# A change to a kernel

A Trainium2 kernel in Tile. Each change is traced through the code before it is run; then its result is given, and at the end why.

## The inputs

From the reference program:

~~~python
kernel_name = 'mk_xattn_seq_d2_seqx_r2_c9be3d'
~~~

The reference program's inputs, by name, type and shape:

~~~text
x: float32 [8, 100, 512]
ctx_1024: float32 [8, 722, 512]
L0_xattn_wq: float32 [512, 512]
L0_xattn_bq: float32 [512]
L0_xattn_wk: float32 [512, 512]
L0_xattn_bk: float32 [512]
L0_xattn_wv: float32 [512, 512]
L0_xattn_bv: float32 [512]
L0_xattn_wo: float32 [512, 512]
L0_xattn_bo: float32 [512]
L0_xattn_ln1_g: float32 [512]
L0_xattn_ln1_b: float32 [512]
L0_xattn_ln2_g: float32 [512]
L0_xattn_ln2_b: float32 [512]
L0_xattn_w1: float32 [512, 2048]
L0_xattn_b1: float32 [2048]
L0_xattn_w2: float32 [2048, 512]
L0_xattn_b2: float32 [512]
L1_xattn_Wq: float32 [512, 1024]
L1_xattn_Wk: float32 [512, 1024]
L1_xattn_Wv: float32 [512, 1024]
L1_xattn_Wfc: float32 [1024, 512]
L1_xattn_gamma: float32 [512]
L1_xattn_beta: float32 [512]
~~~

## The kernel

This version passes the check below. Parts that the changes do not touch are left out, as marked.

~~~python
from contextlib import ExitStack
import concourse.bass as bass
# ... lines 3 to 8 stand in the diff
AF = mybir.ActivationFunctionType
ALU = mybir.AluOpType
AX = mybir.AxisListType
B, SQ, SK, E, FF = 8, 100, 722, 512, 2048
KC = E // 128
HALF = SK // 2
NCH = 6
ROWS = [128, 128, 128, 128, 128, SK - 640]
SQP = 112
TERMS = ((0, 0), (0, 1), (1, 0))
@with_exitstack
def xattn_kernel(
    ctx: ExitStack, tc: tile.TileContext,
    x, cx, wq, bq, wk, bk, wv, bv, wo, bo, g1, b1ln, g2, b2ln, w1, b1, w2, b2,
    Wq, Wk, Wv, Wfc, gamma, beta, out,
):
# ... lines 25 to 45 stand in the diff
        counters[name] = i + 1
# ... lines 47 to 53 stand in the diff
    bqc = cols(bq, KC, "bqc")
    bkc = cols(bk, KC, "bkc")
    bvc = cols(bv, KC, "bvc")
    def psum(shape=(128, 512)):
        return ps_p.tile(list(shape), F32, tag="pp", name="pp")
    def small(n=1, dt=F32, tag="sm"):
        return pool.tile([128, n], dt, tag=f"{tag}{n}", name=f"{tag}{n}", bufs=4)
    def pow2(s, inv, u, k, n):
        t = small(n, I32, "pa")
        nc.vector.tensor_single_scalar(t, u.bitcast(I32), 23, ALU.logical_shift_right)
        t2 = small(n, I32, "pb")
        nc.vector.tensor_scalar(t2, t, 1, None, ALU.add)
        nc.vector.tensor_single_scalar(t, t2, 1, ALU.logical_shift_right)
        nc.vector.tensor_scalar(t2, t, -1, 205 - k, ALU.mult, ALU.add)
        nc.vector.tensor_single_scalar(s.bitcast(I32), t2, 23, ALU.logical_shift_left)
        if inv is not None:
            nc.vector.tensor_scalar(t, t2, -1, 254, ALU.mult, ALU.add)
            nc.vector.tensor_single_scalar(inv.bitcast(I32), t, 23, ALU.logical_shift_left)
    def rsqrt(v, eps, n, p=128, scale=1.0):
        a = small(n, tag="ra")
        nc.vector.tensor_scalar(a[:p], v, eps, None, ALU.add)
        i = small(n, I32, "ri")
        nc.vector.tensor_single_scalar(i[:p], a[:p].bitcast(I32), 1, ALU.logical_shift_right)
        yi = small(n, I32, "ry")
        nc.vector.tensor_scalar(yi[:p], i[:p], -1, 0x5F3759DF, ALU.mult, ALU.add)
        nc.vector.tensor_scalar(a[:p], a[:p], -0.5, None, ALU.mult)
        y = yi.bitcast(F32)
        for it in range(3):
            t = small(n, tag="rt")
            nc.vector.tensor_tensor(t[:p], y[:p], y[:p], ALU.mult)
            nc.vector.tensor_tensor(t[:p], t[:p], a[:p], ALU.mult)
            y2 = small(n, tag="rz")
            nc.vector.scalar_tensor_tensor(y2[:p], t[:p], 1.5, y[:p], ALU.add, ALU.mult)
            y = y2
        if scale != 1.0:
            nc.vector.tensor_scalar(y[:p], y[:p], scale, None, ALU.mult)
        return y
    def colsum(src, n, p=128):
        ps = psum()
        nc.tensor.matmul(out=ps[:, :n], lhsT=ones[:p, :], rhs=src, start=True, stop=True)
        return ps[:, :n]
    def split(hi, lo, src):
# ... lines 96 to 165 stand in the diff
    W1S = dram.tile([FF // 128, 128, KC, 2, 128], F16, name="W1S")
    W2S = dram.tile([FF // 128, 128, 2, E], F16, name="W2S")
    WQS = dram.tile([8, 128, KC, 2, 128], F16, name="WQS")
    WFS = dram.tile([8, 128, 2, E], F16, name="WFS")
    X1 = dram.tile([B, SQ, E], F32, name="X1")
    X2 = dram.tile([B, SQ, E], F32, name="X2")
    def nat():
        return pool.tile([128, E], F32, tag="nat", name="nat", bufs=4)
# ... lines 174 to 182 stand in the diff
        return t
    ucol = const.tile([128, B], F32, name="ucol")
    ctxT = {}
# ... lines 186 to 192 stand in the diff
            for c in range(3 * g, 3 * g + 3):
                n = ROWS[c]
                t = nat()
                nc.sync.dma_start(out=t[:n], in_=cx[b, c * 128 : c * 128 + n, :])
                st = small(6, tag="st")
                nc.vector.bn_stats(st[:n], t[:n])
                nc.vector.bn_aggr(mv[:n, c, :], st[:n])
                ts.append(t)
            rs = rsqrt(mv[:, 3 * g : 3 * g + 3, 1], 1e-5, 3, scale=XS)
# ... lines 202 to 208 stand in the diff
            if g == 1:
                m2 = small(6, tag="m2")
                nc.vector.tensor_tensor(m2, mv[:, :, 0], mv[:, :, 0], ALU.mult)
                nc.vector.tensor_tensor(m2, m2, mv[:, :, 1], ALU.add)
                nc.vector.tensor_reduce(ucol[:, b : b + 1], m2, AX.X, ALU.max)
        return [(2.0, lambda g=g: group(g)) for g in range(2)]
    sc1 = const.tile([128, B], F32, name="sc1")
    isc1 = const.tile([128, B], F32, name="isc1")
    def ctx_scales():
        ps = colsum(ucol, B)
        u = small(B)
        nc.vector.tensor_scalar(u, ps, float(E), None, ALU.mult)
        pow2(sc1, isc1, u, 8, B)
# ... lines 222 to 233 stand in the diff
            m = (n + 15) // 16 * 16
            nc.sync.dma_start_transpose(T[:, :, c * 128 : c * 128 + m], h[:m])
        return [(0.7, lambda c=c: chunk(c)) for c in range(NCH)]
    Vt, KSt, QSt = {}, {}, {}
    def unit_of(u):
        return (0, u, 0) if u < B else (1, (u - B) // 2, (u - B) % 2)
    w1res = {}
    def proj_v(u):
        L, b, hf = unit_of(u)
        def chunk(c):
            if c == 0:
                Vt[u] = pool.tile([128, NCH, 1024], F16, tag="V", name="V")
# ... lines 246 to 261 left out
        L, b, hf = unit_of(u)
        if L == 0:
            q = pool.tile([128, 16, SQ], F16, tag="QS", name="QS")
# ... lines 265 to 269 left out
            q = pool.tile([128, 16, SQ], F16, tag="QS", name="QS").rearrange("p (t h) q -> p t h q", t=2)
# ... lines 271 to 277 left out
    def proj_k(u):
        L, b, hf = unit_of(u)
        kn = {}
        def piece(oc, j):
            w = w0["k"] if L == 0 else w1res["k", hf]
            T = ctxT[L, b]
            if j == 0:
                kn[oc] = pool.tile([128, 2, SK], F16, tag="KN", name="KN", bufs=2)
            K = kn[oc]
            ps = psum()
            sl = slice(j * HALF, (j + 1) * HALF)
            for i, (a, w_) in enumerate(TERMS):
                for kc in range(KC):
                    nc.tensor.matmul(
# ... lines 292 to 298 stand in the diff
                nc.scalar.copy(K[:, 0, sl], ps[:, :HALF])
                nc.vector.tensor_tensor(K[:, 1, sl], ps[:, :HALF], K[:, 0, sl], ALU.subtract)
            if j == 1:
                stack(oc)
        def stack(oc):
            K = kn[oc]
            if L == 0:
                KSt[u, oc] = KS = pool.tile([128, 4, SK], F16, tag="KS", name="KS", bufs=4)
# ... lines 307 to 311 left out
            else:
                if oc % 2 == 0:
                    KSt[u, oc // 2] = pool.tile([128, 4, SK], F16, tag="KS", name="KS", bufs=4)
                KS = KSt[u, oc // 2]
                for j in range(2):
                    for t in range(2):
                        nc.sync.dma_start(
                            out=KS[64 * t : 64 * t + 64, 2 * (oc % 2) + j, :], in_=K[64 * j : 64 * j + 64, t, :])
            if oc == 3:
# ... lines 321 to 327 stand in the diff
        KS, q = KSt[u, h // 4], QSt[u]
        for j in range(2):
            sl = slice(j * HALF, (j + 1) * HALF)
            if L == 0:
                nc.tensor.matmul(out=S[:SQ, j, :HALF], lhsT=q[:, h, :], rhs=KS[:, h % 4, sl], start=True, stop=True)
            else:
                for t in range(2):
                    nc.tensor.matmul(
# ... lines 336 to 347 stand in the diff
        p16 = ring("p16", P16)
        if h % 2 == 0:
            nc.vector.tensor_copy(p16[:SQ, 0, :SK], P)
        else:
# ... lines 352 to 356 left out
    def head_back(u, h, pt):
        L, b, hf = unit_of(u)
# ... lines 359 to 372 left out
        else:
            V = Vt[u].rearrange("p c (h t d) -> p c h t d", t=2, d=64)
# ... lines 375 to 380 left out
        if j == 7:
            finish_o(u, h // 8)
    def finish_o(u, g):
        L, b, hf = unit_of(u)
# ... lines 385 to 397 stand in the diff
    def to_T(src, dst, s=None):
        o = ring("ohl", OHL)
        if s is None:
            split(o[:SQ, :E], o[:SQ, E:], src)
        else:
            nc.vector.tensor_scalar(o[:SQ, :E], src, s, None, ALU.mult)
            nc.vector.scalar_tensor_tensor(o[:SQ, E:], src, s, o[:SQ, :E], ALU.mult, ALU.subtract)
# ... lines 405 to 411 stand in the diff
        n = KC * len(u_list)
        for k in range(n):
            w = wst().rearrange("p (t n) -> p t n", t=2)
            nc.sync.dma_start(out=w, in_=scr[k])
            OT = OTt[u_list[k // KC]]
# ... lines 417 to 422 left out
    invo = const.tile([128, 1], F32, name="invo")
    yT, hT, acc, x2T = {}, {}, {}, {}
    def mean_rs(src, eps, scale=1.0):
        st = small(6, tag="st")
        nc.vector.bn_stats(st[:SQ], src)
        mv = small(2, tag="mv")
        nc.vector.bn_aggr(mv[:SQ], st[:SQ])
        return mv, rsqrt(mv[:SQ, 1:2], eps, 1, SQ, scale)
    def post0(b):
        def fn():
            xb = xs()
            nc.sync.dma_start(out=xb, in_=x[b])
            nc.gpsimd.tensor_tensor(xb, xb, boB, ALU.add)
            ps = project_out([b], WOS)
            x1 = xs()
            nc.vector.scalar_tensor_tensor(x1, ps[:SQ], invo[:SQ], xb, ALU.mult, ALU.add)
# ... lines 439 to 448 stand in the diff
    def ffn(p):
        def norm(j):
            b = 2 * p + j
            acc[b] = a0 = xs()
            nc.sync.dma_start(out=a0, in_=X1[b])
            mv, rs = mean_rs(a0, 1e-5, XS)
# ... lines 455 to 466 stand in the diff
            for i, (a, w_) in enumerate(TERMS):
                for kc in range(KC):
# ... lines 469 to 506 stand in the diff
            ps = psum()
            for i, (a, w_) in enumerate(TERMS):
                for kc in range(KC):
# ... lines 510 to 524 stand in the diff
        def fn():
            xb = xs()
            nc.sync.dma_start(out=xb, in_=X2[b])
            ps = project_out([B + 2 * b, B + 2 * b + 1], WFS)
# ... lines 529 to 531 left out
            nc.vector.scalar_tensor_tensor(y, ps[:SQ], s[:SQ], xb, ALU.mult, ALU.add)
            mv, rs = mean_rs(y, 1e-6)
            nc.vector.tensor_scalar(y, y, mv[:SQ, 0:1], rs[:SQ], ALU.subtract, ALU.mult)
            nc.gpsimd.tensor_tensor(y, y, brow(gamma), ALU.mult)
# ... lines 536 to 687 stand in the diff
                for i, (a, w_) in enumerate(TERMS):
                    for kc in range(KC):
                        nc.tensor.matmul(
# ... lines 691 to 698 stand in the diff
    def merge(lists):
        items = []
        for li, (lo, l) in enumerate(lists):
            tot = sum(c for c, _ in l) or 1.0
            a = 0.0
            for c, f in l:
                items.append((lo + (1.0 - lo) * a / tot, li, lo, c, f))
                a += c
        items.sort(key=lambda t: (t[0], t[1]))
        return [(lo, c, f) for _, _, lo, c, f in items]
# ... lines 709 to 718 stand in the diff
    for u in range(NU):
        if u + 1 < NU:
            fill[u].append(proj_v(u + 1) + proj_k(u + 1))
        if u + 2 < B:
# ... lines 723 to 727 left out
    def after_heads(u, l):
        start[u, len(fill[u])] = 0.4 if u >= B else 0.25
        fill[u].append(l)
    for b in range(B):
        after_heads(b + 1, post0(b))
        after_heads(B + 2 * b + 1, [(0.1, lambda b=b: o_transposed(B + 2 * b))])
# ... lines 734 to 747 stand in the diff
        cut = [len(fs) * i // k for i in range(k + 1)]
        for i in range(k):
            fill[a + i].append(fs[cut[i] : cut[i + 1]])
    for b in range(B):
        fill[7 if b < 4 else 12].append(sig1_finish(b))
    LAG = 2
    pending = []
    for u in range(NU):
        nh = 16 if u < B else 8
        fl = merge([(start.get((u, i), 0.0), f) for i, f in enumerate(fill[u])])
        tot = sum(c for _, c, _ in fl) or 1.0
# ... lines 759 to 779 left out
def kernel(**inputs):
# ... lines 781 to 787 left out
    for name in _INS:
        a = _np.ascontiguousarray(inputs[name])
        arrays[f"in_{name}_dram"] = a
        args.append(nc.dram_tensor(f"in_{name}_dram", a.shape, _mybir.dt.from_np(a.dtype), kind="ExternalInput").ap())
    for i, (shape, dtype) in enumerate(_OUTS):
        dt = _mybir.dt.from_np(_np.dtype(dtype))
        args.append(nc.dram_tensor(f"out_{i}_dram", shape, dt, kind="ExternalOutput").ap())
# ... lines 795 to 799 left out
~~~

## The check

Each version is built for the chip and then run in the instruction-level simulator with its race detector on. The run must end, and the outputs must be finite and agree with the reference within bounds. A version can fail by a data race, a semaphore race, a deadlock, NaN or inf, wrong values, a read of memory that it has not written, or a refusal by the build. The simulator fills memory that was never written with NaN and refuses most reads of bytes that still belong to an earlier tile. Tile gives a tile its slot at its first write; tiles of one tag take their slots in the order in which the code first writes them, while other ready work may be reordered; a deadlock over slots is found when the kernel is built.

## Change 1, to the kernel above

~~~diff
--- before.py
+++ after.py
@@ -3,6 +3,7 @@
 import concourse.tile as tile
 from concourse import mybir
 from concourse._compat import with_exitstack
+from concourse.masks import make_identity
 F32 = mybir.dt.float32
 F16 = mybir.dt.float16
 I32 = mybir.dt.int32
@@ -25,21 +26,30 @@
     nc = tc.nc
     const = ctx.enter_context(tc.tile_pool(name="const", bufs=1))
     pool = ctx.enter_context(tc.tile_pool(name="work", bufs=2))
+    setup = ExitStack()
+    sp = setup.enter_context(tc.tile_pool(name="setup", bufs=1))
     dram = ctx.enter_context(tc.tile_pool(name="scratch", bufs=1, space=bass.MemoryType.DRAM))
     ps_s = ctx.enter_context(tc.tile_pool(name="ps_s", bufs=2, space=bass.MemoryType.PSUM))
-    ps_o = ctx.enter_context(tc.tile_pool(name="ps_o", bufs=2, space=bass.MemoryType.PSUM))
-    ps_p = ctx.enter_context(tc.tile_pool(name="ps_p", bufs=2, space=bass.MemoryType.PSUM))
+    ps_o = ctx.enter_context(tc.tile_pool(name="ps_o", bufs=1, space=bass.MemoryType.PSUM))
+    ps_p = ctx.enter_context(tc.tile_pool(name="ps_p", bufs=3, space=bass.MemoryType.PSUM))
     ones = const.tile([128, 128], F32, name="ones")
     nc.vector.memset(ones, 1.0)
-    def ptile(shape, name, dt=F16):
-        t = const.tile(shape, dt, name=name)
-        nc.gpsimd.memset(t, 0.0)
-        return t
-    hl5 = [ptile([128, 2 * E], f"hl5_{i}") for i in range(2)]
-    mvt = [ptile([128, NCH, 2], f"mv_{i}", F32) for i in range(2)]
-    P16 = [ptile([SQP, 2, 768], f"p16_{i}") for i in range(2)]
-    PT = [ptile([128, 12, 128], f"pt_{i}") for i in range(3)]
-    OHL = [ptile([SQP, 2 * E], f"ohl_{i}") for i in range(2)]
+    ident = const.tile([128, 128], F32, name="ident")
+    make_identity(nc, ident)
+    mvt = [const.tile([128, NCH, 2], F32, name=f"mv_{i}") for i in range(2)]
+    for t in mvt:
+        nc.vector.memset(t, 0.0)
+    P16 = [const.tile([SQP, 2, 768], F16, name=f"p16_{i}") for i in range(2)]
+    PT = [const.tile([128, 12, 128], F16, name=f"pt_{i}") for i in range(3)]
+    OHL = [const.tile([SQP, 2 * E], F16, name=f"ohl_{i}") for i in range(2)]
+    def clear_padding():
+        for t in P16:
+            nc.gpsimd.memset(t[96:SQP], 0.0)
+            nc.gpsimd.memset(t[:, :, SK:768], 0.0)
+        for t in PT:
+            nc.gpsimd.memset(t[:, :, SQP:128], 0.0)
+        for t in OHL:
+            nc.gpsimd.memset(t[96:SQP], 0.0)
     counters = {}
     def ring(name, tiles):
         i = counters.get(name, 0)
@@ -47,7 +57,7 @@
         return tiles[i % len(tiles)]
     def cols(ap, n, name):
         t = const.tile([128, n], F32, name=name)
-        nc.sync.dma_start(out=t, in_=ap.rearrange("(c p) -> p c", p=128))
+        nc.scalar.dma_start(out=t, in_=ap.rearrange("(c p) -> p c", p=128))
         return t
     g1c = cols(g1, KC, "g1c")
     b1lc = cols(b1ln, KC, "b1lc")
@@ -96,70 +106,63 @@
         nc.vector.tensor_copy(hi, src)
         nc.gpsimd.tensor_tensor(lo, src, hi, ALU.subtract)
     XS = 4.0
-    SQS = const.tile([128, 4, 16], F32, name="sqs")
-    wcols = {}
-    def scale_cols(name):
-        t = const.tile([128, 2], F32, name=f"sc_{name}")
-        wcols[name] = t
-        return t
-    def junk():
-        return pool.tile([128, 512], F16, tag="junk", name="junk", bufs=1)
-    def sumsq(dst, raw, scale=1.0):
-        nc.scalar.activation(junk(), raw, AF.Square, scale=scale, accum_out=dst)
-    def bias_cols(dst, raws, bcol, add):
-        n = dst.shape[1]
+    SC = const.tile([128, 2, 17], F32, name="SC")
+    IO, I1, I2, IQ, IK, IV, IF = 0, 1, 5, 9, 11, 13, 15
+    def junk(n=512):
+        return pool.tile([128, n], F16, tag="junk", name="junk", bufs=1)
+    def weighted_rows(raw, c):
+        acc = pool.tile([128, E], F32, tag="nat", name="nat", bufs=4)
+        nc.vector.tensor_scalar(acc, raw[:, 0, :], c[:, 0:1], None, ALU.mult)
+        for kc in range(1, KC):
+            nc.vector.scalar_tensor_tensor(acc, raw[:, kc, :], c[:, kc : kc + 1], acc, ALU.mult, ALU.add)
+        return acc
+    def bias_cols(dst, raw, bcol, add):
+        acc = weighted_rows(raw, bcol)
         ps = psum()
-        for oc in range(n):
-            for kc in range(KC):
-                nc.tensor.matmul(
-                    out=ps[:, oc : oc + 1], lhsT=raws[kc][:, oc * 128 : (oc + 1) * 128],
-                    rhs=bcol[:, kc : kc + 1], start=(kc == 0), stop=(kc == KC - 1))
-        nc.vector.tensor_tensor(dst, ps[:, :n], add, ALU.add)
-    raw0 = {}
-    for name, w, tag, shape in (("k", wk, "V", [128, NCH * 1024]), ("v", wv, "V", [128, NCH * 1024]),
-                                ("q", wq, "ctxT", [128, 8 * 800])):
-        t = pool.tile(shape, F16, tag=tag, name=f"raw_{name}")
-        r = t[:, 0 : 2 * KC * E].bitcast(F32).rearrange("p (c n) -> p c n", c=KC)
-        nc.sync.dma_start(out=r, in_=w.rearrange("(c p) n -> p c n", p=128))
-        raw0[name] = r
-    bias0 = {}
-    u0 = const.tile([128, 3, 2, KC], F32, name="u0")
-    for i, (name, bc) in enumerate((("q", bqc), ("k", bkc), ("v", bvc))):
+        nc.tensor.matmul(out=ps, lhsT=ones, rhs=acc, start=True, stop=True)
+        nc.vector.tensor_tensor(
+            acc.rearrange("p (o n) -> p o n", n=128), ps.rearrange("p (o n) -> p o n", n=128),
+            ident.unsqueeze(1).to_broadcast([128, KC, 128]), ALU.mult)
+        nc.vector.tensor_reduce(dst, acc.rearrange("p (o n) -> p o n", n=128), AX.X, ALU.add)
+        nc.vector.tensor_tensor(dst, dst, add, ALU.add)
+    sig0 = const.tile([128, 1], F32, name="sig0")
+    inv0 = const.tile([128, 3], F32, name="inv0")
+    raw0, bias0, w0, bscaled = {}, {}, {}, {}
+    def load0(name, w):
+        raw0[name] = sp.tile([128, KC, E], F32, tag="raw", name=f"raw_{name}", bufs=2)
+        nc.sync.dma_start(out=raw0[name], in_=w.rearrange("(c p) n -> p c n", p=128))
+    def weight0(i, name, bc):
         r = raw0[name]
+        u = small(8, tag="u0")
         for kc in range(KC):
-            sumsq(u0[:, i, 0, kc : kc + 1], r[:, kc, :], g1c[:, kc : kc + 1])
+            nc.scalar.activation(junk(), r[:, kc, :], AF.Square, scale=g1c[:, kc : kc + 1], accum_out=u[:, kc : kc + 1])
         bb = const.tile([128, KC], F32, name=f"bias_{name}")
-        bias_cols(bb, [r[:, kc, :] for kc in range(KC)], b1lc, bc)
+        bias_cols(bb, r, b1lc, bc)
         bias0[name] = bb
-        nc.vector.tensor_tensor(u0[:, i, 1, :], bb, bb, ALU.mult)
-    ps = colsum(u0.rearrange("p a b c -> p (a b c)"), 24)
-    us = small(6)
-    nc.vector.tensor_reduce(us, ps.rearrange("p (a c) -> p a c", c=KC), AX.X, ALU.add)
-    us3 = us.rearrange("p (a b) -> p a b", b=2)
-    u3 = small(3)
-    nc.vector.tensor_scalar(u3, us3[:, :, 0], float(E), None, ALU.mult)
-    nc.vector.tensor_tensor(u3, u3, us3[:, :, 1], ALU.add)
-    nc.vector.tensor_scalar(u3, u3, 2.0, None, ALU.mult)
-    s0 = const.tile([128, 3], F32, name="s0")
-    inv0 = const.tile([128, 3], F32, name="inv0")
-    pow2(s0, inv0, u3, 0, 3)
-    w0 = {}
-    for i, name in enumerate(("q", "k", "v")):
-        gs = const.tile([128, KC], F32, name=f"gs_{name}")
-        nc.vector.tensor_scalar(gs, g1c, s0[:, i : i + 1], 1.0 / XS, ALU.mult, ALU.mult)
-        w = pool.tile([128, 2, KC, E], F16, tag="wres", name="wres", bufs=4)
+        nc.vector.tensor_tensor(u[:, KC:], bb, bb, ALU.mult)
+        us = small(2, tag="us")
+        nc.vector.tensor_reduce(us, colsum(u, 8).rearrange("p (a c) -> p a c", c=KC), AX.X, ALU.add)
+        ut = small(1, tag="ut")
+        nc.vector.scalar_tensor_tensor(ut, us[:, 0:1], float(E), us[:, 1:2], ALU.mult, ALU.add)
+        nc.vector.tensor_scalar(ut, ut, 2.0, None, ALU.mult)
+        s = small(1, tag="s0")
+        pow2(s, inv0[:, i : i + 1], ut, 0, 1)
+        gs = small(4, tag="gs")
+        nc.vector.tensor_scalar(gs, g1c, s, 1.0 / XS, ALU.mult, ALU.mult)
+        if name == "q":
+            w = sp.tile([128, 2, KC, E], F16, name="wq_hl")
+        else:
+            w = pool.tile([128, 2, KC, E], F16, tag="wres", name="wres", bufs=4)
         for kc in range(KC):
-            nc.scalar.activation(w[:, 0, kc, :], raw0[name][:, kc, :], AF.Copy, scale=gs[:, kc : kc + 1])
-            nc.vector.scalar_tensor_tensor(
-                w[:, 1, kc, :], raw0[name][:, kc, :], gs[:, kc : kc + 1], w[:, 0, kc, :], ALU.mult, ALU.subtract)
+            split_piece(w[:, 0, kc, :], w[:, 1, kc, :], r[:, kc, :], gs[:, kc : kc + 1])
         w0[name] = w
-    bqs = const.tile([128, KC], F32, name="bqs")
-    nc.vector.tensor_scalar(bqs, bias0["q"], s0[:, 0:1], None, ALU.mult)
-    bks = const.tile([128, KC], F32, name="bks")
-    nc.vector.tensor_scalar(bks, bias0["k"], s0[:, 1:2], None, ALU.mult)
-    sig0 = const.tile([128, 1], F32, name="sig0")
-    nc.vector.tensor_tensor(sig0, inv0[:, 0:1], inv0[:, 1:2], ALU.mult)
-    nc.vector.tensor_scalar(sig0, sig0, 32.0 ** -0.5, None, ALU.mult)
+        if name != "v":
+            bs = const.tile([128, KC], F32, name=f"bs_{name}")
+            nc.vector.tensor_scalar(bs, bb, s, None, ALU.mult)
+            bscaled[name] = bs
+    def split_piece(dst_hi, dst_lo, raw, s):
+        nc.scalar.activation(dst_hi, raw, AF.Copy, scale=s)
+        nc.vector.scalar_tensor_tensor(dst_lo, raw, s, dst_hi, ALU.mult, ALU.subtract)
     QD0 = dram.tile([E, 2, B * SQ], F16, name="QD0")
     QD1 = dram.tile([2 * E, 2, B * SQ], F16, name="QD1")
     WOS = dram.tile([KC, 128, 2, E], F16, name="WOS")
@@ -174,9 +177,9 @@
     def hlt():
         return pool.tile([128, 2 * E], F16, tag="hl", name="hl", bufs=2)
     def xs():
-        return pool.tile([SQ, E], F32, tag="xs", name="xs", bufs=4)
+        return more.tile([SQ, E], F32, tag="xs", name="xs", bufs=4)
     def wst():
-        return pool.tile([128, 1024], F16, tag="wst", name="wst", bufs=4)
+        return more.tile([128, 1024], F16, tag="wst", name="wst", bufs=4)
     def brow(row):
         t = xs()
         nc.sync.dma_start(out=t, in_=row.partition_broadcast(SQ))
@@ -186,7 +189,7 @@
     def prep0(b):
         def group(g):
             if g == 0:
-                ctxT[0, b] = pool.tile([128, 8, 800], F16, tag="ctxT", name="ctxT")
+                ctxT[0, b] = pool.tile([128, 8, 736], F16, tag="ctxT", name="ctxT")
             T = ctxT[0, b]
             mv = mvt[b % 2]
             ts = []
@@ -202,7 +205,9 @@
             for j, c in enumerate(range(3 * g, 3 * g + 3)):
                 n, t = ROWS[c], ts[j]
                 nc.vector.tensor_scalar(t[:n], t[:n], mv[:n, c, 0:1], rs[:n, j : j + 1], ALU.subtract, ALU.mult)
-                h = hl5[b % 2] if n < 128 else hlt()
+                h = hlt()
+                if n < 128:
+                    nc.gpsimd.memset(h[64:96], 0.0)
                 split(h[:n, :E], h[:n, E:], t[:n])
                 m = (n + 15) // 16 * 16
                 nc.sync.dma_start_transpose(T[:, :, c * 128 : c * 128 + m], h[:m])
@@ -222,12 +227,14 @@
     def prep1(b):
         def chunk(c):
             if c == 0:
-                ctxT[1, b] = pool.tile([128, 8, 800], F16, tag="ctxT", name="ctxT")
+                ctxT[1, b] = pool.tile([128, 8, 736], F16, tag="ctxT", name="ctxT")
             T = ctxT[1, b]
             n = ROWS[c]
             t = nat()
             nc.sync.dma_start(out=t[:n], in_=cx[b, c * 128 : c * 128 + n, :])
-            h = hl5[b % 2] if n < 128 else hlt()
+            h = hlt()
+            if n < 128:
+                nc.gpsimd.memset(h[64:96], 0.0)
             s = sc1[:n, b : b + 1]
             nc.scalar.activation(h[:n, :E], t[:n], AF.Copy, scale=s)
             nc.vector.scalar_tensor_tensor(h[:n, E:], t[:n], s, h[:n, :E], ALU.mult, ALU.subtract)
@@ -292,7 +299,7 @@
                         out=ps[:, :HALF], lhsT=w[:, w_, kc, oc * 128 : (oc + 1) * 128], rhs=T[:, a * KC + kc, sl],
                         start=(i == 0 and kc == 0), stop=(i == 2 and kc == KC - 1))
             if L == 0:
-                bias = bks[:, oc : oc + 1]
+                bias = bscaled["k"][:, oc : oc + 1]
                 nc.scalar.activation(K[:, 0, sl], ps[:, :HALF], AF.Identity, bias=bias)
                 nc.vector.scalar_tensor_tensor(K[:, 1, sl], ps[:, :HALF], bias, K[:, 0, sl], ALU.add, ALU.subtract)
             else:
@@ -321,7 +328,8 @@
                 load_q(u)
         return [(2.0, lambda oc=oc, j=j: piece(oc, j)) for oc in range(4) for j in range(2)]
     sums, Ot, On = {}, {}, {}
-    sig1 = const.tile([128, B], F32, name="sig1")
+    fo = const.tile([128, 2], F32, name="fo")
+    sig1 = const.tile([128, 2, B], F32, name="sig1")
     def head_front(u, h):
         L, b, hf = unit_of(u)
         S = ps_s.tile([128, 2, 512], F32, tag="S", name="S")
@@ -336,12 +344,12 @@
                         out=S[:SQ, j, :HALF], lhsT=q[:, t, h, :], rhs=KS[:, h % 4, sl], start=(t == 0), stop=(t == 1))
         if h % 8 == 0:
             sums[u, h // 8] = pool.tile([128, 8], F32, tag="sums", name="sums", bufs=3)
-        sg = sig0[:SQ] if L == 0 else sig1[:SQ, b : b + 1]
+        sg = sig0[:SQ] if L == 0 else sig1[:SQ, hf, b : b + 1]
         nm = small(1, tag="nm")
         nc.vector.tensor_reduce(nm[:SQ], S[:SQ, :, :HALF], AX.XY, ALU.max, negate=True)
         nb = small(1, tag="nb")
         nc.vector.tensor_tensor(nb[:SQ], nm[:SQ], sg, ALU.mult)
-        P = pool.tile([SQ, SK], F32, tag="P", name="P", bufs=2)
+        P = more.tile([SQ, SK], F32, tag="P", name="P", bufs=2)
         nc.scalar.activation(
             P.rearrange("p (a k) -> p a k", a=2), S[:SQ, :, :HALF], AF.Exp, bias=nb[:SQ], scale=sg,
             accum_out=sums[u, h // 8][:SQ, h % 8 : h % 8 + 1])
@@ -385,13 +393,14 @@
         rc = small(8, tag="rc")
         nc.vector.reciprocal(rc[:SQ], sums[u, g][:SQ])
         if g == 0:
-            On[u] = pool.tile([SQ, E], F32, tag="On", name="On", bufs=2)
+            On[u] = more.tile([SQ, E], F32, tag="On", name="On", bufs=2)
         if L == 0:
             o = On[u][:, g * 256 : g * 256 + 256].rearrange("p (h d) -> p h d", d=32)
             nc.vector.tensor_reduce(
                 o, Ot[u, g][:SQ].rearrange("p (h t d) -> p h d t", t=2, d=32), AX.X, ALU.add)
             nc.vector.tensor_tensor(o, o, rc[:SQ].unsqueeze(2).to_broadcast([SQ, 8, 32]), ALU.mult)
         else:
+            nc.vector.tensor_scalar(rc[:SQ], rc[:SQ], fo[:SQ, hf : hf + 1], None, ALU.mult)
             nc.vector.tensor_tensor(
                 On[u].rearrange("p (h d) -> p h d", d=64), Ot[u, g][:SQ].rearrange("p (h d) -> p h d", d=64),
                 rc[:SQ].unsqueeze(2).to_broadcast([SQ, 8, 64]), ALU.mult)
@@ -405,7 +414,7 @@
         nc.sync.dma_start_transpose(dst, o)
     OTt = {}
     def o_transposed(u):
-        OTt[u] = pool.tile([128, 8, SQP], F16, tag="OT", name="OT", bufs=3)
+        OTt[u] = more.tile([128, 8, SQP], F16, tag="OT", name="OT", bufs=3)
         to_T(On[u], OTt[u])
     def project_out(u_list, scr):
         ps = psum()
@@ -439,10 +448,10 @@
             nc.sync.dma_start(out=X1[b], in_=x1)
         return [(0.1, lambda: o_transposed(b)), (2.8, fn)]
     b1p = const.tile([128, FF // 128], F32, name="b1p")
-    inv1 = const.tile([128, 1], F32, name="inv1")
-    sh = const.tile([128, 1], F32, name="sh")
+    inv1 = const.tile([128, 4], F32, name="inv1")
+    shb = const.tile([128, 4], F32, name="shb")
+    ish = const.tile([128, 1], F32, name="ish")
     inv2 = const.tile([128, 1], F32, name="inv2")
-    iq1 = const.tile([128, 1], F32, name="iq1")
     invf = const.tile([128, 1], F32, name="invf")
     def pairT(t, i):
         return t[:, i, :].rearrange("p (b q) -> p b q", b=2)[:, :, :SQ]
@@ -455,12 +464,13 @@
             y = xs()
             nc.vector.tensor_scalar(y, a0, mv[:SQ, 0:1], rs[:SQ], ALU.subtract, ALU.mult)
             if j == 0:
-                yT[p] = pool.tile([128, 8, 2 * SQP], F16, tag="yT", name="yT", bufs=1)
+                yT[p] = more.tile([128, 8, 2 * SQP], F16, tag="yT", name="yT", bufs=1)
             to_T(y, yT[p][:, :, j * SQP : (j + 1) * SQP])
             nc.gpsimd.tensor_tensor(a0, a0, brow(b2), ALU.add)
+        hp = {}
         def up(f):
             if f % 8 == 0:
-                hT[p] = pool.tile([128, 8, 2, 2 * SQ], F16, tag="hT", name="hT", bufs=1)
+                hp[0] = more.tile([128, 8, 2 * SQ], F32, tag="big", name="h")
             w = wst().rearrange("p (c t n) -> p c t n", c=KC, t=2)
             nc.sync.dma_start(out=w, in_=W1S[f])
             ps = psum()
@@ -469,38 +479,52 @@
                     nc.tensor.matmul(
                         out=ps[:, : 2 * SQ].rearrange("p (b q) -> p b q", b=2), lhsT=w[:, kc, w_, :],
                         rhs=pairT(yT[p], a * KC + kc), start=(i == 0 and kc == 0), stop=(i == 2 and kc == KC - 1))
-            h = pool.tile([128, 2 * SQ], F32, tag="h", name="h")
-            nc.scalar.activation(h, ps[:, : 2 * SQ], AF.Gelu, bias=b1p[:, f : f + 1], scale=inv1)
-            hi, lo = hT[p][:, f % 8, 0, :], hT[p][:, f % 8, 1, :]
-            nc.vector.tensor_scalar(hi, h, sh, None, ALU.mult)
-            nc.vector.scalar_tensor_tensor(lo, h, sh, hi, ALU.mult, ALU.subtract)
-        def down(k, j):
-            b = 2 * p + j
-            ps = psum()
-            for f in range(8):
-                w = wst().rearrange("p (t n) -> p t n", t=2)
-                nc.sync.dma_start(out=w, in_=W2S[8 * k + f])
+            nc.vector.tensor_scalar(
+                hp[0][:, f % 8, :], ps[:, : 2 * SQ], inv1[:, f // 4 : f // 4 + 1], b1p[:, f : f + 1], ALU.mult, ALU.add)
+        def act(k):
+            h = hp[0]
+            nc.scalar.activation(h, h, AF.Gelu)
+            hT[p] = more.tile([128, 8, 2, 2 * SQ], F16, tag="big", name="hT")
+            for g in range(2):
+                sl = slice(4 * g, 4 * g + 4)
+                s = shb[:, 2 * k + g : 2 * k + g + 1]
+                hi, lo = hT[p][:, sl, 0, :], hT[p][:, sl, 1, :]
+                nc.vector.tensor_scalar(hi, h[:, sl, :], s, None, ALU.mult)
+                nc.vector.scalar_tensor_tensor(lo, h[:, sl, :], s, hi, ALU.mult, ALU.subtract)
+        pd = {}
+        def down(k, f):
+            if f == 0:
+                pd[0], pd[1] = psum(), psum()
+            w = wst().rearrange("p (t n) -> p t n", t=2)
+            nc.sync.dma_start(out=w, in_=W2S[8 * k + f])
+            for j in range(2):
                 for i, (a, w_) in enumerate(TERMS):
                     nc.tensor.matmul(
-                        out=ps[:SQ], lhsT=hT[p][:, f, a, j * SQ : (j + 1) * SQ], rhs=w[:, w_, :],
+                        out=pd[j][:SQ], lhsT=hT[p][:, f, a, j * SQ : (j + 1) * SQ], rhs=w[:, w_, :],
                         start=(f == 0 and i == 0), stop=(f == 7 and i == 2))
-            nc.vector.scalar_tensor_tensor(acc[b], ps[:SQ], inv2[:SQ], acc[b], ALU.mult, ALU.add)
-            if k == 1:
-                x2 = acc[b]
-                nc.sync.dma_start(out=X2[b], in_=x2)
-                sq = small(1, tag="sq")
-                nc.scalar.activation(junk()[:SQ], x2, AF.Square, accum_out=sq[:SQ])
-                u = small(1, tag="u")
-                nc.vector.tensor_copy(u, colsum(sq[:SQ], 1, SQ))
-                s = small(1, tag="sx")
-                inv = small(1, tag="isx")
-                pow2(s, inv, u, 8, 1)
-                sg = sig1[:, b : b + 1]
-                nc.vector.tensor_tensor(sg, inv, iq1, ALU.mult)
-                nc.vector.tensor_scalar(sg, sg, 0.125, None, ALU.mult)
-                if j == 0:
-                    x2T[p] = pool.tile([128, 8, 2 * SQP], F16, tag="yT", name="x2T", bufs=1)
-                to_T(x2, x2T[p][:, :, j * SQP : (j + 1) * SQP], s[:SQ])
+            if f < 7:
+                return
+            for j in range(2):
+                b = 2 * p + j
+                nc.vector.scalar_tensor_tensor(acc[b], pd[j][:SQ], inv2[:SQ], acc[b], ALU.mult, ALU.add)
+                if k == 1:
+                    residual(b, j)
+        def residual(b, j):
+            x2 = acc[b]
+            nc.sync.dma_start(out=X2[b], in_=x2)
+            sq = small(1, tag="sq")
+            nc.scalar.activation(junk()[:SQ], x2, AF.Square, accum_out=sq[:SQ])
+            u = small(1, tag="u")
+            nc.vector.tensor_copy(u, colsum(sq[:SQ], 1, SQ))
+            s = small(1, tag="sx")
+            inv = small(1, tag="isx")
+            pow2(s, inv, u, 8, 1)
+            nc.vector.tensor_tensor(
+                sig1[:, :, b], inv.to_broadcast([128, 2]), SC[:, 1, IQ : IQ + 2], ALU.mult)
+            nc.vector.tensor_scalar(sig1[:, :, b], sig1[:, :, b], 0.125, None, ALU.mult)
+            if j == 0:
+                x2T[p] = more.tile([128, 8, 2 * SQP], F16, tag="yT", name="x2T", bufs=1)
+            to_T(x2, x2T[p][:, :, j * SQP : (j + 1) * SQP], s[:SQ])
         def query(oc):
             w = wst().rearrange("p (c t n) -> p c t n", c=KC, t=2)
             nc.sync.dma_start(out=w, in_=WQS[oc])
@@ -510,15 +534,16 @@
                     nc.tensor.matmul(
                         out=ps[:, : 2 * SQ].rearrange("p (b q) -> p b q", b=2), lhsT=w[:, kc, w_, :],
                         rhs=pairT(x2T[p], a * KC + kc), start=(i == 0 and kc == 0), stop=(i == 2 and kc == KC - 1))
-            qn = pool.tile([128, 2, 400], F16, tag="QN", name="QN")
-            nc.scalar.copy(qn[:, 0, : 2 * SQ], ps[:, : 2 * SQ])
-            nc.vector.tensor_tensor(qn[:, 1, : 2 * SQ], ps[:, : 2 * SQ], qn[:, 0, : 2 * SQ], ALU.subtract)
+            qn = more.tile([128, 2, 2 * SQ], F16, tag="QN", name="QN")
+            nc.scalar.copy(qn[:, 0, :], ps[:, : 2 * SQ])
+            nc.vector.tensor_tensor(qn[:, 1, :], ps[:, : 2 * SQ], qn[:, 0, :], ALU.subtract)
             nc.sync.dma_start(
-                out=QD1[oc * 128 : (oc + 1) * 128, :, 2 * p * SQ : (2 * p + 2) * SQ], in_=qn[:, :, : 2 * SQ])
+                out=QD1[oc * 128 : (oc + 1) * 128, :, 2 * p * SQ : (2 * p + 2) * SQ], in_=qn)
         fs = [(0.5, lambda j=j: norm(j)) for j in range(2)]
         for k in range(2):
             fs += [(1.1, lambda f=f: up(f)) for f in range(8 * k, 8 * k + 8)]
-            fs += [(5.2, lambda k=k, j=j: down(k, j)) for j in range(2)]
+            fs.append((0.1, lambda k=k: act(k)))
+            fs += [(1.3, lambda k=k, f=f: down(k, f)) for f in range(8)]
         qs = [(1.1, lambda oc=oc: query(oc)) for oc in range(8)]
         return fs + qs
     def post1(b):
@@ -536,152 +561,133 @@
             nc.gpsimd.tensor_tensor(y, y, brow(beta), ALU.add)
             nc.sync.dma_start(out=out[b], in_=y)
         return [(5.3, fn)]
-    def raw_piece(w, r, c):
-        t = nat()
-        nc.sync.dma_start(out=t, in_=w[r * 128 : (r + 1) * 128, c * E : (c + 1) * E])
-        return t
-    usq = {}
-    def norm_pieces(name, w, g=None, extra=None):
-        nr, ncb = w.shape[0] // 128, w.shape[1] // E
-        fs = []
-        def col(c, raws):
-            if c == 0 and not raws and name not in usq:
-                usq[name] = const.tile([128, nr * ncb], F32, name=f"usq_{name}")
-        def block(c, rs):
-            if name not in usq:
-                usq[name] = const.tile([128, nr * ncb], F32, name=f"usq_{name}")
-            raws = []
-            for r in rs:
-                t = raw_piece(w, r, c)
-                sumsq(usq[name][:, c * nr + r : c * nr + r + 1], t, 1.0 if g is None else g[:, r : r + 1])
-                raws.append(t)
-            if extra is not None:
-                extra(c, raws)
-        for c in range(ncb):
-            for r in range(0, nr, 4):
-                fs.append((0.8, lambda c=c, r=r: block(c, range(r, r + 4))))
-        return fs
-    def total(name):
-        n = usq[name].shape[1]
-        ps = colsum(usq[name], n)
-        u = small(1, tag="ut")
-        nc.vector.tensor_reduce(u, ps, AX.X, ALU.add)
-        return u
-    def split_piece(dst_hi, dst_lo, raw, s):
-        nc.scalar.activation(dst_hi, raw, AF.Copy, scale=s)
-        nc.vector.scalar_tensor_tensor(dst_lo, raw, s, dst_hi, ALU.mult, ALU.subtract)
-    def split_stream(w, scol, store, order):
-        def one(r, c):
-            t = raw_piece(w, r, c)
-            h = hlt()
-            split_piece(h[:, :E], h[:, E:], t, scol(r))
-            store(r, c, h)
-        return [(0.5, lambda r=r, c=c: one(r, c)) for r, c in order]
-    def rows_store(scr):
-        return lambda r, c, h: nc.sync.dma_start(out=scr[r], in_=h.rearrange("p (t n) -> p t n", t=2))
-    def cols_store(scr):
-        def f(r, c, h):
-            hv = h.rearrange("p (t f n) -> p t f n", t=2, n=128)
-            for t in range(2):
-                nc.sync.dma_start(out=scr[4 * c : 4 * c + 4, :, r, t, :].rearrange("f p n -> p f n"), in_=hv[:, t])
-        return f
+    usum = const.tile([128, 4], F32, name="usum")
+    def block(w, r, c, col, g=None, extra=None, scales=None, store=None, dst=None):
+        raw = more.tile([128, KC, E], F32, tag="big", name="raw")
+        nc.sync.dma_start(
+            out=raw, in_=w[r * E : (r + 1) * E, c * E : (c + 1) * E].rearrange("(c p) n -> p c n", p=128))
+        u = small(4, tag="ub")
+        for kc in range(KC):
+            nc.scalar.activation(
+                junk(), raw[:, kc, :], AF.Square, scale=1.0 if g is None else g[:, kc : kc + 1],
+                accum_out=u[:, kc : kc + 1])
+        ut = small(1, tag="ut")
+        nc.vector.tensor_reduce(ut, colsum(u, KC), AX.X, ALU.add)
+        pow2(SC[:, 0, col : col + 1], SC[:, 1, col : col + 1], ut, 7, 1)
+        if extra is not None:
+            extra(raw, ut)
+        if scales is not None:
+            scales()
+        s = SC[:, 0, col : col + 1]
+        if g is None:
+            sc = [s] * KC
+        else:
+            gs = small(4, tag="gs")
+            nc.vector.tensor_scalar(gs, g, s, None, ALU.mult)
+            sc = [gs[:, kc : kc + 1] for kc in range(KC)]
+        if dst is not None:
+            for kc in range(KC):
+                split_piece(dst[:, 0, kc, :], dst[:, 1, kc, :], raw[:, kc, :], sc[kc])
+            return
+        o = more.tile([128, 4, 1024], F16, tag="big", name="whl")
+        if store[1] == "rows":
+            v = o.rearrange("p c (t n) -> p c t n", t=2)
+            for kc in range(KC):
+                split_piece(v[:, kc, 0, :], v[:, kc, 1, :], raw[:, kc, :], sc[kc])
+        else:
+            v = o.rearrange("p f (c t n) -> p f c t n", c=KC, t=2)
+            for kc in range(KC):
+                split_piece(v[:, :, kc, 0, :], v[:, :, kc, 1, :], raw[:, kc, :].rearrange("p (f n) -> p f n", n=128), sc[kc])
+        scr, _, at = store
+        nc.sync.dma_start(
+            out=scr[at : at + 4].rearrange("f p a b -> p f (a b)") if store[1] == "rows"
+            else scr[at : at + 4].rearrange("f p a b c -> p f (a b c)"), in_=o)
     def jobs_wo():
-        boR = {}
-        def extra(c, raws):
+        def extra(raw, ut):
+            a = weighted_rows(raw, bias0["v"])
             ps = psum()
-            for kc in range(KC):
-                bb = pool.tile([128, SQ], F32, tag="bb", name="bb", bufs=1)
-                nc.vector.tensor_copy(bb, bias0["v"][:, kc : kc + 1].to_broadcast([128, SQ]))
-                nc.tensor.matmul(out=ps[:SQ], lhsT=bb, rhs=raws[kc], start=(kc == 0), stop=(kc == KC - 1))
+            nc.tensor.matmul(out=ps[:SQ], lhsT=ones[:, :SQ], rhs=a, start=True, stop=True)
             nc.vector.tensor_tensor(boB, ps[:SQ], brow(bo), ALU.add)
-        so = scale_cols("o")
         def scales():
-            pow2(so[:, 0:1], so[:, 1:2], total("o"), 7, 1)
-            nc.vector.tensor_tensor(invo, so[:, 1:2], inv0[:, 2:3], ALU.mult)
-        return (norm_pieces("o", wo, extra=extra) + [(0.3, scales)]
-                + split_stream(wo, lambda r: so[:, 0:1], rows_store(WOS), [(r, 0) for r in range(4)]))
+            nc.vector.tensor_tensor(invo, SC[:, 1, IO : IO + 1], inv0[:, 2:3], ALU.mult)
+        return [(JC, lambda: block(wo, 0, 0, IO, extra=extra, scales=scales, store=(WOS, "rows", 0)))]
+    JC = 4.0
     def jobs_w1():
         g2c = cols(g2, KC, "g2c")
         b2lc = cols(b2ln, KC, "b2lc")
         b1c = cols(b1, FF // 128, "b1c")
-        def extra(c, raws):
-            bias_cols(b1p[:, 4 * c : 4 * c + 4], raws, b2lc, b1c[:, 4 * c : 4 * c + 4])
-        s1 = scale_cols("1")
-        gs = const.tile([128, KC], F32, name="gs_1")
+        def one(c):
+            def extra(raw, ut):
+                nc.vector.tensor_copy(usum[:, c : c + 1], ut)
+                bias_cols(b1p[:, 4 * c : 4 * c + 4], raw, b2lc, b1c[:, 4 * c : 4 * c + 4])
+            block(w1, 0, c, I1 + c, g=g2c, extra=extra, store=(W1S, "cols", 4 * c))
         def scales():
-            u = total("1")
-            pow2(s1[:, 0:1], s1[:, 1:2], u, 7, 1)
-            nc.vector.tensor_scalar(inv1, s1[:, 1:2], 1.0 / XS, None, ALU.mult)
-            nc.vector.tensor_scalar(gs, g2c, s1[:, 0:1], None, ALU.mult)
+            nc.vector.tensor_scalar(inv1, SC[:, 1, I1 : I1 + 4], 1.0 / XS, None, ALU.mult)
             bb = small(16, tag="bsq")
             nc.vector.tensor_tensor(bb, b1p, b1p, ALU.mult)
-            ub = small(1, tag="ub")
+            ub = small(1, tag="u")
             nc.vector.tensor_reduce(ub, colsum(bb, 16), AX.X, ALU.add)
+            u = small(1, tag="ut")
+            nc.vector.tensor_reduce(u, usum, AX.X, ALU.add)
             uh = small(1, tag="uh")
             nc.vector.scalar_tensor_tensor(uh, u, float(E), ub, ALU.mult, ALU.add)
             nc.vector.tensor_scalar(uh, uh, 2.0, None, ALU.mult)
-            sht = scale_cols("h")
-            pow2(sht[:, 0:1], sht[:, 1:2], uh, 0, 1)
-            nc.vector.tensor_copy(sh, sht[:, 0:1])
-        return (norm_pieces("1", w1, g=g2c, extra=extra) + [(0.3, scales)]
-                + split_stream(w1, lambda r: gs[:, r : r + 1], cols_store(W1S),
-                               [(r, c) for c in range(4) for r in range(4)]))
+            pow2(shb[:, 0:1], ish, uh, 0, 1)
+        return [(JC, lambda c=c: one(c)) for c in range(4)] + [(0.3, scales)]
     def jobs_w2():
-        s2 = scale_cols("2")
         def scales():
-            pow2(s2[:, 0:1], s2[:, 1:2], total("2"), 7, 1)
-            nc.vector.tensor_tensor(inv2, s2[:, 1:2], wcols["h"][:, 1:2], ALU.mult)
-        return (norm_pieces("2", w2) + [(0.3, scales)]
-                + split_stream(w2, lambda r: s2[:, 0:1], rows_store(W2S), [(r, 0) for r in range(16)]))
+            m = small(1, tag="sx")
+            nc.vector.tensor_reduce(m, SC[:, 0, I2 : I2 + 4], AX.X, ALU.min)
+            nc.vector.tensor_tensor(m, m, shb[:, 0:1], ALU.mult)
+            nc.vector.tensor_scalar(shb, SC[:, 1, I2 : I2 + 4], m, None, ALU.mult)
+            nc.vector.tensor_reduce(m, SC[:, 1, I2 : I2 + 4], AX.X, ALU.max)
+            nc.vector.tensor_tensor(inv2, m, ish, ALU.mult)
+        return [(JC, lambda r=r: block(w2, r, 0, I2 + r, store=(W2S, "rows", 4 * r))) for r in range(4)] + [(0.3, scales)]
     def jobs_wq1():
-        s = scale_cols("q1")
+        return [(JC, lambda c=c: block(Wq, 0, c, IQ + c, store=(WQS, "cols", 4 * c))) for c in range(2)]
+    def jobs_wfc():
         def scales():
-            pow2(s[:, 0:1], s[:, 1:2], total("q1"), 7, 1)
-            nc.vector.tensor_copy(iq1, s[:, 1:2])
-        return (norm_pieces("q1", Wq) + [(0.3, scales)]
-                + split_stream(Wq, lambda r: s[:, 0:1], cols_store(WQS), [(r, c) for c in range(2) for r in range(4)]))
-    def jobs_wfc():
-        s = scale_cols("f")
-        def scales():
-            pow2(s[:, 0:1], s[:, 1:2], total("f"), 7, 1)
-            nc.vector.tensor_tensor(invf, s[:, 1:2], wcols["v1"][:, 1:2], ALU.mult)
-        return (norm_pieces("f", Wfc) + [(0.3, scales)]
-                + split_stream(Wfc, lambda r: s[:, 0:1], rows_store(WFS), [(r, 0) for r in range(8)]))
-    def jobs_kv_norm():
-        def scales():
-            for n in ("k1", "v1"):
-                s = scale_cols(n)
-                pow2(s[:, 0:1], s[:, 1:2], total(n), 7, 1)
-        return norm_pieces("k1", Wk) + norm_pieces("v1", Wv) + [(0.3, scales)]
-    def jobs_kv_split(hf):
-        def one(n, w, kc):
-            if kc == 0:
-                w1res[n, hf] = pool.tile([128, 2, KC, E], F16, tag="wres", name="wres", bufs=4)
-            t = raw_piece(w, kc, hf)
-            split_piece(w1res[n, hf][:, 0, kc, :], w1res[n, hf][:, 1, kc, :], t, wcols[n + "1"][:, 0:1])
-        return [(0.5, lambda n=n, w=w, kc=kc: one(n, w, kc)) for n, w in (("v", Wv), ("k", Wk)) for kc in range(KC)]
+            s, i = small(2, tag="sf"), small(2, tag="if")
+            m = small(1, tag="sx")
+            nc.vector.tensor_tensor(s, SC[:, 0, IV : IV + 2], SC[:, 0, IF : IF + 2], ALU.mult)
+            nc.vector.tensor_tensor(i, SC[:, 1, IV : IV + 2], SC[:, 1, IF : IF + 2], ALU.mult)
+            nc.vector.tensor_reduce(m, s, AX.X, ALU.min)
+            nc.vector.tensor_scalar(fo, i, m, None, ALU.mult)
+            nc.vector.tensor_reduce(invf, i, AX.X, ALU.max)
+        return [(JC, lambda r=r: block(Wfc, r, 0, IF + r, store=(WFS, "rows", 4 * r))) for r in range(2)] + [(0.3, scales)]
+    def jobs_kv(hf):
+        def one(n, w, col):
+            w1res[n, hf] = pool.tile([128, 2, KC, E], F16, tag="wres", name="wres", bufs=4)
+            block(w, 0, hf, col + hf, dst=w1res[n, hf])
+        return [(JC, lambda n=n, w=w, c=c: one(n, w, c)) for n, w, c in (("v", Wv, IV), ("k", Wk, IK))]
     def sig1_finish(b):
         def fn():
-            sg = sig1[:, b : b + 1]
-            nc.vector.tensor_tensor(sg, sg, isc1[:, b : b + 1], ALU.mult)
-            nc.vector.tensor_tensor(sg, sg, wcols["k1"][:, 1:2], ALU.mult)
+            sg = sig1[:, :, b]
+            nc.vector.tensor_scalar(sg, sg, isc1[:, b : b + 1], None, ALU.mult)
+            nc.vector.tensor_tensor(sg, sg, SC[:, 1, IK : IK + 2], ALU.mult)
         return [(0.1, fn)]
-    def queries0():
-        xT = pool.tile([128, 8, 800], F16, tag="ctxT", name="xqT")
+    xT = sp.tile([128, 8, 800], F16, name="xqT")
+    def queries0_in():
         xf = x.rearrange("b q e -> (b q) e")
+        xn = sp.tile([128, 7, E], F32, name="xn")
+        nc.sync.dma_start(out=xn[:, :6, :], in_=xf[:768].rearrange("(r p) e -> p r e", p=128))
+        nc.sync.dma_start(out=xn[:32, 6, :], in_=xf[768:])
+        mv = sp.tile([128, 7, 2], F32, name="xmv")
+        nc.vector.memset(mv, 0.0)
         for r in range(7):
             n = 128 if r < 6 else 32
-            t = nat()
-            nc.sync.dma_start(out=t[:n], in_=xf[r * 128 : r * 128 + n, :])
             st = small(6, tag="st")
-            nc.vector.bn_stats(st[:n], t[:n])
-            mv = small(2, tag="mv")
-            nc.vector.bn_aggr(mv[:n], st[:n])
-            rs = rsqrt(mv[:n, 1:2], 1e-5, 1, n, XS)
-            nc.vector.tensor_scalar(t[:n], t[:n], mv[:n, 0:1], rs[:n], ALU.subtract, ALU.mult)
+            nc.vector.bn_stats(st[:n], xn[:n, r, :])
+            nc.vector.bn_aggr(mv[:n, r, :], st[:n])
+        rs = rsqrt(mv[:, :, 1], 1e-5, 7, 128, XS)
+        for r in range(7):
+            n = 128 if r < 6 else 32
+            t = xn[:n, r, :]
+            nc.vector.tensor_scalar(t, t, mv[:n, r, 0:1], rs[:n, r : r + 1], ALU.subtract, ALU.mult)
             h = hlt()
-            split(h[:n, :E], h[:n, E:], t[:n])
+            split(h[:n, :E], h[:n, E:], t)
             nc.sync.dma_start_transpose(xT[:, :, r * 128 : r * 128 + n], h[:n])
+    def queries0_mm():
         for j in range(2):
             for oc in range(KC):
                 ps = psum()
@@ -691,8 +697,8 @@
                             out=ps[:, :400], lhsT=w0["q"][:, w_, kc, oc * 128 : (oc + 1) * 128],
                             rhs=xT[:, a * KC + kc, j * 400 : (j + 1) * 400],
                             start=(i == 0 and kc == 0), stop=(i == 2 and kc == KC - 1))
-                bias = bqs[:, oc : oc + 1]
-                qn = pool.tile([128, 2, 400], F16, tag="QN", name="QN")
+                bias = bscaled["q"][:, oc : oc + 1]
+                qn = sp.tile([128, 2, 400], F16, tag="QN0", name="QN0", bufs=1)
                 nc.scalar.activation(qn[:, 0], ps[:, :400], AF.Identity, bias=bias)
                 nc.vector.scalar_tensor_tensor(qn[:, 1], ps[:, :400], bias, qn[:, 0], ALU.add, ALU.subtract)
                 nc.sync.dma_start(out=QD0[oc * 128 : (oc + 1) * 128, :, j * 400 : (j + 1) * 400], in_=qn)
@@ -709,10 +715,26 @@
     def run(l):
         for _, f in l:
             f()
-    queries0()
-    run(prep0(0))
+    load0("v", wv)
+    p0 = prep0(0)
+    run(p0[:1])
+    load0("k", wk)
+    weight0(2, "v", bvc)
+    run(p0[1:])
+    load0("q", wq)
+    weight0(1, "k", bkc)
+    queries0_in()
+    weight0(0, "q", bqc)
+    nc.vector.tensor_tensor(sig0, inv0[:, 0:1], inv0[:, 1:2], ALU.mult)
+    nc.vector.tensor_scalar(sig0, sig0, 32.0 ** -0.5, None, ALU.mult)
+    clear_padding()
     run(proj_v(0))
-    run(proj_k(0))
+    k0 = proj_k(0)
+    run(k0[:-1])
+    queries0_mm()
+    run(k0[-1:])
+    setup.close()
+    more = ctx.enter_context(tc.tile_pool(name="more", bufs=2, reuse_waits="tile"))
     run(prep0(1))
     NU = 3 * B
     fill = {u: [] for u in range(NU)}
@@ -734,14 +756,10 @@
         if b < B - 1:
             after_heads(B + 2 * b + 2, [(0.1, lambda b=b: o_transposed(B + 2 * b + 1))] + post1(b))
     fill[0].append(jobs_wo() + jobs_w1())
-    j2 = jobs_w2()
-    fill[1].append(j2[:12])
-    fill[2].append(j2[12:])
-    fill[2].append(jobs_wq1())
-    fill[4].append(jobs_kv_norm())
-    fill[5].append(jobs_kv_split(0))
+    fill[1].append(jobs_w2())
+    fill[2].append(jobs_wq1() + jobs_kv(0))
     fill[6].append(jobs_wfc())
-    fill[7].append(jobs_kv_split(1))
+    fill[7].append(jobs_kv(1))
     for p, (a, e) in enumerate(((3, 5), (5, 7), (7, 9), (9, 12))):
         fs = ffn(p)
         k = e - a
~~~

### Trace

1. Hunks in diff order.
 - Imports: `make_identity`.
 - Pools: a `setup` pool is added; `ps_o` goes from 2 to 1 buffer and `ps_p` from 2 to 3. The ring tiles `P16`, `PT`, `OHL` get partial clears in `clear_padding()`; `hl5` is gone.
 - `cols` loads move to the scalar queue.
 - Layer-0 weights: `load0`/`weight0`, tag `raw` with 2 buffers, new `bias_cols` through `ident`; one scale per 512-wide block in `SC`.
 - `xs`, `wst`, `P`, `On`, `OT`, `yT`, `QN` move to the pool `more`.
 - `ctxT` is 736 columns wide rather than 800; the short chunk uses `hlt()` with a clear of `h[64:96]`.
 - `sig1` becomes [128, 2, B], and `fo` scales the output of layer 1.
 - FFN: `up` fills an F32 tile `h` of tag `big`, `act` makes `hT` of tag `big`, and `down` runs per `f` with two PSUM tiles held.
 - Jobs: `block` loads `raw` (tag `big`) and makes `whl` (tag `big`).
 - Prologue reordered; `setup.close()` and then `more` with `bufs=2`.
 - Schedule: `fill[0]`, `fill[1]`, `fill[2]`, `fill[6]`, `fill[7]` get the new jobs.

2. Padding. Is an uncleared byte read after the memsets shrink? The last chunk has n = 722 - 640 = 82 rows and m = 96. `nc.gpsimd.memset(h[64:96], 0.0)` comes before the writes of `h[:82]`, so rows 82 to 95 are zero. The transpose fills columns 640 to 735, exactly the width 736. `P16` gets rows 96 to 111 and columns 722 to 767; heads write rows 0 to 99 and columns 0 to 721. `OHL` is covered in the same way. The width 736 holds both halves of 361 that `sl` reads. The V lines are left out, but in the old code columns 736 to 799 were never written either, so a read there would already have been caught. No fault here.

3. PSUM banks. `ps_s` holds [128, 2, 512] F32, 4 KiB or 2 banks, twice: 4 banks. `ps_o` takes 1, if its hidden tile is one bank, and `ps_p` takes 3. The sum is 8. With one `ps_o` buffer, `finish_o` for group g is coded before the first write of the following group, so the tile drains in code order. The `ps_o` write lines are left out.

4. `pd[0], pd[1] = psum(), psum()` stay held over eight `down` items. That leaves one `ps_p` slot for interleaved work. `block`, `bias_cols`, `piece` and `query` each hold one tile and read it before the next. In `residual`, `pd[0]` was already read when `colsum` asks for a slot. One slot is enough there.

5. New `bias_cols`: `matmul(out=ps, lhsT=ones, rhs=acc)` sums over partitions into 512 columns, one bank. The product takes one PSUM input and one SBUF input, within the Trainium skill's PSUM page, which allows VectorE at most one tensor from PSUM. Masking with `ident` and reducing over n leaves column o*128+p on partition p. The result is right. `bias0["v"]` exists before `jobs_wo` runs.

6. Prologue. Tag `raw` has 2 slots: v, k, then q, whose load comes after `weight0(2, "v", bvc)` releases v. `w0["q"]` is written before `queries0_mm()`, and `QD0` is written before `k0[-1:]` calls `load_q`. That order stands.

7. SBUF total, printed tiles only, bytes per partition.
 - New constants: 512 + 512 + 96 + 6144 + 9216 + 4096 = 20576.
 - New work pool: V 24576, ctxT 23552, wres 32768, QS 6400, KN 5776, KS 23104, nat 8192, hl 4096, junk 1024 = 129488.
 - `setup`: raw 16384, wq_hl 8192, xqT 12800, xn 14336, xmv 56, QN0 1600 = 53368.
 - `more`: xs 8192, wst 8192, P 5776, On 4096, OT 5376, yT 3584, big 16384, QN 1600 = 53200.
 - The larger phase gives 203432. The old version's like tiles give about 202500. Small tags and hidden constants add several KiB to both, against the about 208 KiB of the Trainium skill's SBUF page. The margin is thin; a refusal for space is not shown.

8. Tag `big`. `more` has `bufs=2` and no `big` tile overrides it: two slots for `h`, `hT`, `raw` and `whl`. Does any code point need three at once? Inside `act`, `h` and `hT` are live: two. Inside `block` with `store`, `raw` and `whl` are live: two. So a `block` with `store` must not run while `h` or `hT` is live.

9. Where do the two meet? `ffn(p)` yields 2 norms, then per k 8 `up`, 1 `act`, 8 `down`, then 8 queries: 2 + 17 + 17 + 8 = 44. For p = 1, (a, e) = (5, 7), k = 2 and `cut` is [0, 22, 44]. Indices 2–9 are `up` for k = 0, 10 is `act`, 11–18 are `down`, 19–26 are `up` for f = 8..15, 27 is `act`, 28–35 are `down`. Unit 5 ends with index 21, so f = 8, 9, 10 have run. `h` was first written at index 19 and stays live until `act` at index 27 in unit 6.

10. `fill[6].append(jobs_wfc())` stands before the FFN append loop. In `merge` the first Wfc block has key 0.0, and its list index is lower than that of the FFN list, so it comes before index 22. `jobs_wfc` uses `store=(WFS, "rows", 4 * r)`, hence both `raw` and `whl`.

11. Slots at that point: `h` holds one, `raw` takes the other. `split_piece(v[:, kc, 0, :], ...)` is the first write of `whl` and needs a third. `raw` is released only after the split pieces have read it, and these write `whl`. `h` is released only after `act`, whose `tensor_scalar` writes `hT`, itself a `big` tile first written after `whl` in code order. Neither slot can come free: a closed cycle. Could `start` move either list? Only `after_heads` sets it, for other list indices. Could the left-out driver lines defer unit 5's items? That would still leave `h` allocated before index 27 and the block in between, unless items were reordered across the merge.

12. Other overlaps. The second Wfc block sits at 4.0/8.3 = 0.48 in unit 6. `down` for k = 1 spans about 5.6/24.8 = 0.23 up to its last item at 14.7/24.8 = 0.59, so `hT` is live and the same shortage recurs. `fill[7]` uses `dst`, only `raw`, and fits with one live FFN tile. Units 0 to 2 have no FFN and pass. `reuse_waits="tile"` changes how a reuse waits; nothing printed suggests it adds a slot.

13. Remaining operands. `sig1[:, :, b]` with `SC[:, 1, IK : IK + 2]` is [128, 2] on each side; `fo` is written in unit 6, before layer 1 begins at unit 8. These hold.

14. Weighing: the slot cycle over `big` in unit 6 follows from code order on every schedule. Space is tight but no overflow is shown. The forecast is a deadlock over slots, found at the build.

Verdict before the run: it deadlocks (chance of passing: 7 in 100).

### Result

The version deadlocked.

~~~text
DeadlockException: Deadlock detected!
Tile whl_7286 (needed by I-7287, InstActivation from kernel.py::164) is waiting for a slot of tag 'big' of pool 'more' (bufs=2); all of that tag's slots are held by h_7080, raw_7262.
Tile wst_7598 (needed by I-7599, InstDMACopy from kernel.py::424) is waiting for a slot of tag 'wst' (without tag= or offset=, a tile's tag is its name) of pool 'more' (bufs=4); all of that tag's slots are held by wst_7528, wst_7583, wst_7588, wst_7593.
Tile hl_9740 (needed by I-9741, InstActivation from kernel.py::239) is waiting for a slot of tag 'hl' (without tag= or offset=, a tile's tag is its name) of pool 'work' (bufs=2); all of that tag's slots are held by hl_9479, hl_9609.
Tile ctxT_9476 (needed by I-9482, InstDmaTransposeAnt from kernel.py::242) is waiting for a slot of tag 'ctxT' (without tag= or offset=, a tile's tag is its name) of pool 'work' (bufs=2); all of that tag's slots are held by ctxT_6134, ctxT_7368.
Tile QS_10321 (needed by I-10322, InstDMACopy from kernel.py::281) is waiting for a slot of tag 'QS' (without tag= or offset=, a tile's tag is its name) of pool 'work' (bufs=2); all of that tag's slots are held by QS_8334, QS_9400.
Tile nat_11136 (needed by I-11137, InstDMACopy from kernel.py::234) is waiting for a slot of tag 'nat' (without tag= or offset=, a tile's tag is its name) of pool 'work' (bufs=4); all of that tag's slots are held by nat_10040, nat_10209, nat_9738, nat_9880.
If the tiles on a line above must be live at the same time, raise bufs= for their tag or give some of them another tag.
  line 813, in kernel: with _tile.TileContext(nc) as tc:
~~~

## Trying a fix

Steps 8 to 11 found it: whl_7286 needs a third `big` slot (bufs=2) beside h_7080 and raw_7262. Wfc blocks must precede FFN. Step 13 errs: `fo` and early `sig1_finish` read `SC` columns IV+1 (14) and IK+1 (12) before `jobs_kv(1)` writes them; both belong after it.

~~~diff
--- before.py
+++ after.py
@@ -758,7 +758,7 @@
     fill[0].append(jobs_wo() + jobs_w1())
     fill[1].append(jobs_w2())
-    fill[2].append(jobs_wq1() + jobs_kv(0))
-    fill[6].append(jobs_wfc())
-    fill[7].append(jobs_kv(1))
+    wfc = jobs_wfc()
+    fill[2].append(jobs_wq1() + wfc[:2] + jobs_kv(0))
+    fill[7].append(jobs_kv(1) + wfc[2:] + [f for b in range(4) for f in sig1_finish(b)])
     for p, (a, e) in enumerate(((3, 5), (5, 7), (7, 9), (9, 12))):
         fs = ffn(p)
@@ -767,6 +767,6 @@
         for i in range(k):
             fill[a + i].append(fs[cut[i] : cut[i + 1]])
-    for b in range(B):
-        fill[7 if b < 4 else 12].append(sig1_finish(b))
+    for b in range(4, B):
+        fill[12].append(sig1_finish(b))
     LAG = 2
     pending = []
~~~

Unit 2 has no FFN, so `raw` and `whl` get both `big` slots. In unit 7 `jobs_kv(1)` takes only `raw`, and the list order puts both scale reads after columns 12 and 14, yet before unit 8 needs them. No tile is added, so the space total stays. The risk is a third fault: Pool clears overlapping later Pool writes, one `ps_o` buffer, or left-out driver lines. A pass is likelier than not. Chance of passing: 73 in 100.

The patched version passed the check.

The pass confirms that the patched order removes the slot cycle and cures the fault for the check; it was not run on a chip. No run tested the move of the scale reads alone. "Wfc blocks must precede FFN" is too strong: a place after `ffn(1)` and before `ffn(2)` leaves both slots free too. Given up is the Wfc blocks' place in unit 6, beside layer 0's heads there. The buffer counts stay.

## Why change 1 failed

A slot held across work items counts against every item merged in between, and a wait is hopeless when each holder's last use needs the waiting tile itself, as for `raw`, or a tile of the tag first written after it, as for `h`. Before the change `h` and `hT` had tags of their own, and the weight pieces used `nat` and `hl`, so side jobs took no slot of `h` or `hT`. `jobs_kv_norm` in `fill[4]` also wrote all `k1` and `v1` scales before their readers.

On a chip. The build stops while the instructions are being ordered, so no program exists and nothing reaches a chip.

The trace in hindsight. The item counts of step 9, the merge key of step 10 and the closed cycle of step 11 decided the case, and they hold.

Step 13 is false where it lets `fo` stand because it is written in unit 6: its operand is not complete there. It also misses the order of `sig1_finish(b)` for b below 4, which has key 0.0 in unit 7, while the block that writes column `IK + 1` has key 0.5. The deadlock stopped the build before either read could run, so neither was shown as a failure. The patched version orders both after `jobs_kv(1)`.

Step 12 overstates the second overlap, and so does the `hT` half of the rule in step 8. `hT` is freed by `down` items, which write no `big` tile and can run while `whl` waits, so the printed code shows a wait there and no closed cycle. That overlap is gone from the patched version too.

The patched version keeps the buffers and passed, which settles the space doubt of step 7. Step 3 rested partly on left-out `ps_o` lines.

To carry over. When one tag is shared by tiles of separately merged work lists, count the tiles live at once across the interleaving, including those carried from one unit to the next, against `bufs`. Where the count is higher, check whether some holder can be released without the waiting write: if so the write only waits, and if not the build deadlocks. When such jobs share a table of scales, check also that each column is written before the item that reads it.
